# Per-node feature rows moved from the Pool engine onto ScalarE and VectorE, with staged stores to DRAM and a retimed gather schedule

A Trainium2 kernel in raw Bass, reviewed for correctness before it was run.

## The reference

~~~python
import numpy as np
import jax
import jax.numpy as jnp
def _softmax(x, axis=-1):
    return jax.nn.softmax(x, axis=axis)
def _gelu(x):
    return jax.nn.gelu(x, approximate=True)
def _silu(x):
    return jax.nn.silu(x)
def _sigmoid(x):
    return jax.nn.sigmoid(x)
def _layernorm(x, axis=-1, eps=1e-05):
    m = jnp.mean(x, axis=axis, keepdims=True)
    v = jnp.var(x, axis=axis, keepdims=True)
    return (x - m) / jnp.sqrt(v + eps)
def _scatter_add(tgt, idx, src, axis=0):
    return tgt.at[idx].add(src)
def _segment_sum(src, seg, n):
    return jax.ops.segment_sum(src, seg, n)
kernel_name = 'mk_gps_d1_gnn_r8_34b063'
def setup_inputs(seed: int=0):
    np.random.seed(seed)
    _w = jnp.asarray
    def _rec_inputs():
        import jax
        import jax.numpy as jnp
        _gk = jax.random.key(seed)
        x = -0.0002117 + 1 * jax.random.normal(jax.random.fold_in(_gk, 1), (6250, 256), jnp.float32)
        _s = jax.random.randint(jax.random.fold_in(_gk, 2), (100000,), 0, 6250, jnp.int32)
        _d = jax.random.randint(jax.random.fold_in(_gk, 3), (100000,), 0, 6250, jnp.int32)
        _loop = jnp.arange(6250, dtype=jnp.int32)
        src = jnp.concatenate([_s, _d, _loop])
        dst = jnp.concatenate([_d, _s, _loop])
        _o = jnp.argsort(dst, stable=True)
        src = src[_o]
        dst = dst[_o]
        return (x, src, dst)
    x, src, dst = _rec_inputs()
    def _L0_gnn_setup():
        import jax, jax.numpy as jnp
        import numpy as np
        N_NODES = 12500
        N_EDGES = 400000
        IN_FEAT = 256
        OUT_FEAT = 256
        EPS = 1e-12
        key = jax.random.key(seed)
        k1, k2, k3, k4, k5 = jax.random.split(key, 5)
        x = jax.random.normal(k1, (N_NODES, IN_FEAT), dtype=jnp.float32)
        W = jax.random.normal(k2, (IN_FEAT, OUT_FEAT), dtype=jnp.float32) / np.sqrt(IN_FEAT)
        b = jax.random.normal(k3, (OUT_FEAT,), dtype=jnp.float32) * 0.01
        src = jax.random.randint(k4, (N_EDGES,), 0, N_NODES, dtype=jnp.int32)
        dst = jax.random.randint(k5, (N_EDGES,), 0, N_NODES, dtype=jnp.int32)
        return {'x': x, 'W': W, 'b': b, 'src': src, 'dst': dst}
    _L0_gnn_all = _L0_gnn_setup()
    _L0_gnn_in = {k: v for k, v in _L0_gnn_all.items() if k in ('W', 'b')}
    del _L0_gnn_all
    def _L0_mix_setup():
        import jax, jax.numpy as jnp
        import numpy as np
        HEADS, DIM_HEAD = (8, 64)
        EPS = 1e-05
        def instance_norm(t):
            mu = jnp.mean(t, axis=-1, keepdims=True)
            var = jnp.mean((t - mu) ** 2, axis=-1, keepdims=True)
            return (t - mu) * jax.lax.rsqrt(var + EPS)
        key = jax.random.key(seed)
        k1, k2, k3, k4 = jax.random.split(key, 4)
        B, N, D = (8, 1024, 256)
        inner = HEADS * DIM_HEAD
        x = jax.random.normal(k1, (B, N, D), jnp.float32)
        w_qkv = jax.random.normal(k2, (3 * inner, D), jnp.float32) / np.sqrt(D).astype(np.float32)
        w_out = jax.random.normal(k3, (D, inner), jnp.float32) / np.sqrt(inner).astype(np.float32)
        b_out = 0.01 * jax.random.normal(k4, (D,), jnp.float32)
        return {'x': x, 'w_qkv': w_qkv, 'w_out': w_out, 'b_out': b_out}
    _L0_mix_all = _L0_mix_setup()
    _L0_mix_in = {k: v for k, v in _L0_mix_all.items() if k in ('w_qkv', 'w_out', 'b_out')}
    del _L0_mix_all
    def _L0_ffn_setup():
        import math
        import jax, jax.numpy as jnp
        import numpy as np
        CAPACITY_FACTOR = 1.25
        key = jax.random.key(seed)
        ks = jax.random.split(key, 5)
        B, L, D, F, E = (8, 1024, 256, 1024, 8)
        h = jax.random.normal(ks[0], (B, L, D), dtype=jnp.float32)
        gate_w = jax.random.normal(ks[1], (D, E), dtype=jnp.float32) * 0.02
        gate_b = jnp.zeros((E,), dtype=jnp.float32)
        w1 = jax.random.normal(ks[2], (E, D, F), dtype=jnp.float32) * (1.0 / math.sqrt(D))
        b1 = jnp.zeros((E, F), dtype=jnp.float32)
        w2 = jax.random.normal(ks[3], (E, F, D), dtype=jnp.float32) * (1.0 / math.sqrt(F))
        b2 = jnp.zeros((E, D), dtype=jnp.float32)
        return {'h': h, 'gate_w': gate_w, 'gate_b': gate_b, 'w1': w1, 'b1': b1, 'w2': w2, 'b2': b2}
    _L0_ffn_all = _L0_ffn_setup()
    _L0_ffn_in = {k: v for k, v in _L0_ffn_all.items() if k in ('gate_w', 'gate_b', 'w1', 'b1', 'w2', 'b2')}
    del _L0_ffn_all
    return {'x': x, 'src': src, 'dst': dst, 'L0_gnn_W': _L0_gnn_in['W'], 'L0_gnn_b': _L0_gnn_in['b'], 'L0_mix_w_qkv': _L0_mix_in['w_qkv'], 'L0_mix_w_out': _L0_mix_in['w_out'], 'L0_mix_b_out': _L0_mix_in['b_out'], 'L0_ffn_gate_w': _L0_ffn_in['gate_w'], 'L0_ffn_gate_b': _L0_ffn_in['gate_b'], 'L0_ffn_w1': _L0_ffn_in['w1'], 'L0_ffn_b1': _L0_ffn_in['b1'], 'L0_ffn_w2': _L0_ffn_in['w2'], 'L0_ffn_b2': _L0_ffn_in['b2']}
def reference(x, src, dst, L0_gnn_W, L0_gnn_b, L0_mix_w_qkv, L0_mix_w_out, L0_mix_b_out, L0_ffn_gate_w, L0_ffn_gate_b, L0_ffn_w1, L0_ffn_b1, L0_ffn_w2, L0_ffn_b2):
    import jax
    import jax.numpy as jnp
    def _L0_gnn_ref(x, W, b, src, dst):
        import jax, jax.numpy as jnp
        import numpy as np
        N_NODES = 12500
        N_EDGES = 400000
        IN_FEAT = 256
        OUT_FEAT = 256
        EPS = 1e-12
        N = x.shape[0]
        ones = jnp.ones(src.shape[0], dtype=x.dtype)
        deg_out = jnp.maximum(jax.ops.segment_sum(ones, src, num_segments=N), 1.0)
        deg_in = jnp.maximum(jax.ops.segment_sum(ones, dst, num_segments=N), 1.0)
        h = x * jax.lax.rsqrt(deg_out)[:, None]
        agg = jax.ops.segment_sum(h[src], dst, num_segments=N)
        h = agg * jax.lax.rsqrt(deg_in)[:, None]
        h = h @ W + b
        h = jax.nn.relu(h)
        nrm = jnp.maximum(jnp.linalg.norm(h, axis=1, keepdims=True), EPS)
        return h / nrm
    def _L0_mix_ref(x, w_qkv, w_out, b_out):
        import jax, jax.numpy as jnp
        import numpy as np
        HEADS, DIM_HEAD = (8, 64)
        EPS = 1e-05
        def instance_norm(t):
            mu = jnp.mean(t, axis=-1, keepdims=True)
            var = jnp.mean((t - mu) ** 2, axis=-1, keepdims=True)
            return (t - mu) * jax.lax.rsqrt(var + EPS)
        B, N, _ = x.shape
        H, Dh = (HEADS, DIM_HEAD)
        qkv = jnp.einsum('bnd,ed->bne', x, w_qkv)
        q, k, v = jnp.split(qkv, 3, axis=-1)
        def to_heads(t):
            return t.reshape(B, N, H, Dh).transpose(0, 2, 1, 3)
        q, k, v = (to_heads(q), to_heads(k), to_heads(v))
        k = instance_norm(k)
        v = instance_norm(v)
        dots = jnp.einsum('bhnd,bhne->bhde', k, v)
        out = jnp.einsum('bhnd,bhde->bhne', q, dots) / N
        out = out.transpose(0, 2, 1, 3).reshape(B, N, H * Dh)
        return jnp.einsum('bne,de->bnd', out, w_out) + b_out
    def _L0_ffn_ref(h, gate_w, gate_b, w1, b1, w2, b2):
        import math
        import jax, jax.numpy as jnp
        import numpy as np
        CAPACITY_FACTOR = 1.25
        B, L, D = h.shape
        E = gate_w.shape[1]
        T = B * L
        C = max(1, math.ceil(CAPACITY_FACTOR * T / E))
        x = h.reshape(T, D)
        logits = x @ gate_w + gate_b
        probs = jax.nn.softmax(logits, axis=-1)
        idx = jnp.argmax(probs, axis=-1)
        prb = jnp.take_along_axis(probs, idx[:, None], axis=1)[:, 0]
        one_hot = jax.nn.one_hot(idx, E, dtype=jnp.float32)
        pos = (jnp.cumsum(one_hot, axis=0) * one_hot).sum(-1).astype(jnp.int32) - 1
        kept = pos < C
        pos_safe = jnp.where(kept, pos, C)
        buf = jnp.zeros((E, C, D), dtype=h.dtype).at[idx, pos_safe].set(x, mode='drop')
        hmid = jax.nn.relu(jnp.einsum('ecd,edf->ecf', buf, w1) + b1[:, None, :])
        ybuf = jnp.einsum('ecf,efd->ecd', hmid, w2) + b2[:, None, :]
        pos_g = jnp.minimum(pos, C - 1)
        y_tok = ybuf[idx, pos_g] * (prb * kept)[:, None]
        y = y_tok.reshape(B, L, D)
        y = jnp.nan_to_num(y, nan=0.0, posinf=10000.0, neginf=-10000.0)
        return y
    xn = _layernorm(x, axis=-1)
    x = x + _L0_gnn_ref(xn, L0_gnn_W, L0_gnn_b, src, dst) + _L0_mix_ref(xn[None], L0_mix_w_qkv, L0_mix_w_out, L0_mix_b_out)[0]
    x = x + _L0_ffn_ref(_layernorm(x, axis=-1)[None], L0_ffn_gate_w, L0_ffn_gate_b, L0_ffn_w1, L0_ffn_b1, L0_ffn_w2, L0_ffn_b2)[0]
    return x
_drawn_inputs = setup_inputs
def setup_inputs(seed=0):
    import zlib
    import numpy as np
    out = dict(_drawn_inputs(seed))
    spreads = {'L0_ffn_gate_b': (0.0, 0.1), 'L0_ffn_b1': (0.0, 0.691), 'L0_ffn_b2': (0.0, 0.488)}
    factors = {'L0_gnn_b': 8.0, 'L0_mix_b_out': 4.807}
    for name, (base, spread) in spreads.items():
        noise = np.random.default_rng([zlib.crc32(name.encode()), seed]).standard_normal(out[name].shape)
        drawn = base * np.exp(spread * noise) if base else spread * noise
        out[name] = jnp.asarray(drawn.astype(out[name].dtype))
    for name, factor in factors.items():
        out[name] = (out[name] * factor).astype(out[name].dtype)
    return out
~~~

## The kernel before

This version passed the check below.

Parts that the change does not touch are left out, as marked.

~~~python
import concourse.bass as bass
import numpy as np
from concourse import mybir
from collections import namedtuple
from contextlib import ExitStack
F32 = mybir.dt.float32
F32R = mybir.dt.float32r
F16 = mybir.dt.float16
BF16 = mybir.dt.bfloat16
I32 = mybir.dt.int32
ALU = mybir.AluOpType
ACT = mybir.ActivationFunctionType
AX = mybir.AxisListType
P = 128
N = 6250
D = 256
DC = D // P
E = 206250
NB = -(-N // P)
NPAD = NB * P
LAST = N - (NB - 1) * P
EP = -(-E // P)
TAIL = E - (P - 1) * EP
HT = 32
NBE = NB + NB % 2
LOW = 64
HIGH = NPAD // LOW
HS = -(-EP // HT)
NT = HS * HT
HBUF = 2
HFIRST = 4
HLEAD = 1
ROW = 125
NROW = E // ROW
SC = 15
SP_ = NROW // SC
assert ROW * NROW == E and SC * SP_ == NROW and EP >= TAIL > 0
SLOT = 64
TILES = P // 2
CHUNK = 16
CG = CHUNK // 4
CHUNKS = TILES // CHUNK
GROUP = 4
SLOTS = TILES // GROUP
RING = 4
XMAX = E // SLOT + 1
H = 8
DH = 64
INNER = H * DH
IC = INNER // P
NE = 8
FF = 1024
FC = FF // P
CAP = -(-5 * N // (4 * NE))
CT = -(-CAP // P)
CROWS = CT * P
CLAST = CAP - (CT - 1) * P
CEVEN = -(-CAP // 2) * 2
HSCALE = 2048.0
TOKW = 2 * D
NQ = NB // 2
EPS = 1e-5
KV_C = 22
H_LATE = {KV_C: (21, 22, 23, *range(24, 35)), KV_C + 1: (*range(35, 40), *range(9)), NQ: (9, 10, 11, *range(40, NB))}
H_POOL = range(12, 21)
N_LATE = sum(len(t) for t in H_LATE.values())
H_TILES = 3
N_TILES = N_LATE - len(H_LATE[NQ]) + H_TILES
HPLACES = (0, 2)
assert HFIRST + HBUF + HBUF * KV_C + HLEAD == HS and KV_C + 2 == NQ
assert sorted((*H_POOL, *(t for ts in H_LATE.values() for t in ts))) == [*range(NB)]
assert all(t < 2 * q + 2 for q, ts in H_LATE.items() for t in ts)
G_PAIR, G_FIRST = 5, 3
EB = 7
ROW_PAIR = 3
assert 0 < NB % ROW_PAIR and 2 + NB // ROW_PAIR < KV_C
assert NB % EB == 0
KSTEP = 256.0
MIX_STEPS = 6
FIN_STEPS = MIX_STEPS + 1
GROUP_STEPS = 17
ROUTES = ((0, 8), (8, 15), (15, 21), (21, 23))
assert all(a[1] == b[0] for a, b in zip(ROUTES, ROUTES[1:])) and ROUTES[-1][1] == NQ - 1
ROUTE_W = 2 * max(b - a for a, b in ROUTES)
TINY = 1e-30
DG = D + NE
GROUPS = ((0, CT // 2), (CT // 2, CT // 4), (CT // 2 + CT // 4, CT - CT // 2 - CT // 4))
UPS = len(GROUPS) * FC
Y_STEPS = 2
NY = 4
NH = 4
XB = 6
GATHERED = (7, 13, 19)
GB = 2 * len(GATHERED)
GROUNDS = 36
OVER = 2
OVER_AT, OVER_IDX, OVER_ROWS_AT = 30, 8, 30
OVER_MARKS, OVER_SUMS, OVER_COPY = 16, 8, 5
GACC = 2
GSPACE = 24
GATHER_AT, GATHER_STEP = 2.5, 0.15
SCATTER_EACH, SCATTER_BLOCK = 3, 5
HG = 7
H_GROUPS = (3, 4, 0, 2, 5, 6, 1)
DENSE = [b for b in range(NB) if b // 2 not in GATHERED]
AT_POS = {b: p for p, b in enumerate(DENSE)}
assert NB % HG == 0 and HG * D <= 2048 and GROUNDS % GACC == 0 and GROUNDS <= SLOT
ROWS_LATE = {1: 2, 2: 3}
def finish_starts():
    starts = []
    for q in range(NQ - 1):
        ready = 0 if q in GATHERED else (AT_POS[2 * q + 1] + 2) * SLOTS
        starts.append(max([ready] + [s + GSPACE for s in starts[-1:]]))
    assert all(s % CG == 0 for s in starts) and all(starts[q] - starts[q - 1] == GSPACE for q in GATHERED)
    assert starts[NQ - 2] + 2 * SLOTS == len(DENSE) * SLOTS
    return starts
def build(nc, x, src, dst, gnn_w, gnn_b, w_qkv, w_out, b_out, gate_w, gate_b, w1, b1, w2, b2, out):
    ctx = ExitStack()
    def sb(name, shape, dt=F32):
        return ctx.enter_context(nc.sbuf_tensor(name, shape, dt))
    def sem(name):
        return ctx.enter_context(nc.semaphore(name))
    def dram(name, shape, dt=F32):
        return nc.dram_tensor(name, shape, dt, kind="Internal").ap()
# ... lines 125 to 130 left out
    def room(stack, name, shape, dt=F32):
        return stack.enter_context(nc.sbuf_tensor(name, shape, dt, side="right"))
# ... lines 133 to 145 left out
    ATN = NB * P // 2
    AT = [reg_a[:, k * ATN:(k + 1) * ATN].bitcast(F16).rearrange("p (h d) -> p h d", h=NB) for k in range(2)]
    HIN, LON = CHUNK * 2 * NB // 2, CHUNK * P // 2
# ... lines 149 to 156 left out
    WN = DC * FF
# ... lines 158 to 160 left out
    GXN = CT * TOKW
# ... lines 162 to 177 left out
    o = 2 * NT
    hi_i, lo_i = (reg_c[:, o + k * NT:o + (k + 1) * NT].bitcast(I32) for k in range(2))
    assert 2 * NT <= HBUF * (LOW + HIGH) * HT // 2
    oh_lo, oh_hi = [], []
    for _ in range(HBUF):
        oh_lo.append(reg_c[:, o:o + LOW * HT // 2].bitcast(F16).rearrange("p (t v) -> p t v", t=HT))
        o += LOW * HT // 2
        oh_hi.append(reg_c[:, o:o + HIGH * HT // 2].bitcast(F16).rearrange("p (t v) -> p t v", t=HT))
        o += HIGH * HT // 2
    next_row, next_col, fold = reg_c[:, o:o + P], reg_c[:, o + P:o + 2 * P], reg_c[:, o + 2 * P:o + 2 * P + LOW]
    o += 3 * P
    assert o <= 8832
    lo_ring = [reg_c[:, k * LON:(k + 1) * LON].bitcast(F16).rearrange("p (t v) -> p t v", t=CHUNK)
               for k in range(RING + 1)]
    o = (RING + 1) * LON
    h_left = reg_c[:, o:o + 2 * D].rearrange("p (m d) -> p m d", m=2)
    xn2_hl = reg_c[:, o:o + 2 * D].bitcast(F16).rearrange("p (l m d) -> p l m d", l=2, m=2)
    o += 2 * D
    key_t = [reg_c[:, o + k * SLOT:o + (k + 1) * SLOT].bitcast(F16).rearrange("p (w j) -> p w j", w=2) for k in range(2)]
    o += 2 * SLOT
    x_keys = reg_c[:, o:o + SLOT].bitcast(F16).rearrange("p (w j) -> p w j", w=2)
    o += SLOT
    kT_all = [reg_c[:, o + 2 * k * SLOT:o + 2 * (k + 1) * SLOT].bitcast(F16).rearrange("p (w t u) -> p w t u", w=2, u=2)
              for k in range(3)]
    kT, x_kT = kT_all[0:2], kT_all[2]
    o += 6 * SLOT
    x_src, x_lo = (reg_c[:, o + j * SLOT:o + (j + 1) * SLOT].bitcast(I32) for j in range(2))
    o += 2 * SLOT
    key_i = reg_c[:, o:o + 2 * SLOT].bitcast(I32).rearrange("p (w j) -> p w j", w=2)
    o += 2 * SLOT
    def route_room(n):
# ... lines 209 to 292 left out
    OG = GB * OVER
# ... lines 294 to 339 left out
    bank = [ctx.enter_context(nc.psum_tensor(f"bank{k}", [P, 512], F32)) for k in range(8)]
# ... lines 341 to 364 left out
    consts, x_in, w_in, pool_c = sem("consts"), [sem(f"x_in{g}") for g in range(4)], sem("w_in"), sem("pool_c")
    w_in2, wkv_in = sem("w_in2"), sem("wkv_in")
    head_set, head_cnt, row_set, rows_in = (
        sem("head_set"), sem("head_cnt"), sem("row_set"), sem("rows_in"))
    rows_ok, sums_set = sem("rows_ok"), sem("sums_set")
    edge_set, end_ready, degin_set, degT_ready, more_set, more_out = (
        sem(n) for n in ("edge_set", "end_ready", "degin_set", "degT_ready", "more_set", "more_out"))
    slots_in, key_int = sem("slots_in"), sem("key_int")
    hi_set, hist_out, deg_ready = sem("hi_set"), sem("hist_out"), sem("deg_ready")
    wT_ready, wT_out = sem("wT_ready"), sem("wT_out")
    hot_ready, hot_used, hist_done = sem("hot_ready"), sem("hot_used"), sem("hist_done")
    deg_rt, deg_ok = sem("deg_rt"), sem("deg_ok")
    deg_set = sem("deg_set")
    ln_act, ln_var, ln_rec, ln_bias, xn_set = (sem(n) for n in ("ln_act", "ln_var", "ln_rec", "ln_bias", "xn_set"))
    edge_pool = sem("edge_pool")
    h_hi, h_lo, h_pool = sem("h_hi"), sem("h_lo"), sem("h_pool")
    dve_pre, gw_in = sem("dve_pre"), sem("gw_in")
    xnT_set, hw_ready, hw_out = sem("xnT_set"), sem("hw_ready"), sem("hw_out")
    passed, base_set, kv_v = sem("passed"), sem("base_set"), sem("kv_v")
    key_set, key_ready, key_out, tiles_set, tile_ready, tile_out = (
        sem(n) for n in ("key_set", "key_ready", "key_out", "tiles_set", "tile_ready", "tile_out"))
    agg_done, agg_out = sem("agg_done"), sem("agg_out")
    h_stored, idx_set, acc_out = sem("h_stored"), sem("idx_set"), sem("acc_out")
    x_done = sem("x_done")
    either = [sem(f"round_or_gather{n}") for n in range(9)]
    x_pool, x_in_s, x_dve, x_key, x_keyT, x_keyT_out, x_tiles, x_tile, x_tile_out = either
    acc_in = [[either[m * GACC + k] for k in range(GACC)] for m in range(2)]
    over_src_in, over_row_in, over_pe, over_set, sparse_dve = either[4:9]
    kvT_ready, kvT_out, xnT_st = sem("kvT_ready"), sem("kvT_out"), sem("xnT_st")
    kv_ready, kv_sq, k_out, kv_dve, kv_root, v_out, dots_done = (
        sem(n) for n in ("kv_ready", "kv_sq", "k_out", "kv_dve", "kv_root", "v_out", "dots_done"))
    wkv_prep, mix_prep = sem("wkv_prep"), sem("mix_prep")
    WKV = {n: i + 1 for i, n in enumerate((
        "sq_set", "n2_ready", "norm_set", "norm_rt"))}
    unit_set, unit_hi, unit_lo = sem("unit_set"), sem("unit_hi"), sem("unit_lo")
    MIX = {n: i + 1 for i, n in enumerate((
# ... lines 401 to 458 left out
    XG = [(0, 4), (4, 20), (24, 24)]
    starts = finish_starts()
    gs_of = [g_s if q in (0, NQ - 2, NQ - 1) or q % 2 == 0 else g_alt for q in range(NQ)]
    KEYS_AT, MIX_AT = 2, 9
    GroupAt = namedtuple("GroupAt", "choose exps count route")
    GROUP_AT = GroupAt(0, 6, 8, 8)
    group_pos = [-(-(starts[q1 - 1] + 2 * SLOTS) // SLOTS) for _, q1 in ROUTES[:-1]]
    gs_of = [g_s if q in (0, NQ - 2, NQ - 1) or q % 2 == 0 else g_alt for q in range(NQ)]
    KEYS_AT, MIX_AT = 2, 9
    GroupAt = namedtuple("GroupAt", "choose exps count route")
    GROUP_AT = GroupAt(0, 6, 8, 8)
# ... lines 470 to 472 left out
    def active(p, s):
        at = p * SLOTS + s
        return [(q, at - starts[q]) for q in range(NQ - 1) if 0 <= at - starts[q] < 2 * SLOTS]
    def main_phase(eng, gnn, prepare, first, second, tail, sparse, group, ahead=None):
        def blocks(with_rounds):
            for b in range(3):
# ... lines 479 to 541 left out
    def last_block(b):
        return fixed(b, NB - 1)
    def h_tiles(q, half):
        first = sum(len(t) for p, t in H_LATE.items() if p < q)
        cut = H_TILES if q == NQ else len(H_LATE[q]) // 2
# ... lines 547 to 579 left out
    def _(sp):
# ... lines 581 to 590 left out
        for g, (t, n) in enumerate(XG):
# ... lines 592 to 594 left out
            sp.dma_start(xn_all[:, t:t + n, :],
                         x[t * P:(t + n) * P, :].rearrange("(t p) d -> p t d", p=P)).then_inc(x_in[g], 16)
        sp.dma_start(xn_all[0:LAST, NB - 1, :], x[(NB - 1) * P:N, :]).then_inc(x_in[3], 16)
        sp.dma_start(src_pad[0:E].rearrange("(p j) -> p j", p=SP_), src.rearrange("(p j) -> p j", p=SP_)
                     ).then_inc(pad_src, 16)
# ... lines 600 to 607 left out
        sp.dma_start(gate_b_bc[:, :], gate_b.rearrange("(a d) -> a d", a=1).to_broadcast([P, NE])).then_inc(w_in2, 16)
        def pair_rows(rows, q):
            first, n = q * (2 * P), 2 * P
            if blocks_of(q) == 1:
# ... lines 612 to 679 left out
    def _(pool):
        g = nc.gpsimd
        g.memset(src_raw[:, TAIL:NT], NPAD - 1).then_inc(pads_set, 1)
        g.memset(xn_all[:, NB - 1, :], 0.0).then_inc(pads_set, 1)
        g.memset(head_raw[:, SC:SC + 1], NPAD - 1).then_inc(pads_set, 1)
        g.iota(iota_v[:, :], pattern=[[1, P]], base=0, channel_multiplier=0,
# ... lines 686 to 734 left out
        g.tensor_copy(utri16[:, :], utri[:, :]).then_inc(consts, 1)
        g.tensor_scalar(less16[:, :], ident[:, :], -1.0 / HSCALE, None, ALU.mult).then_inc(consts, 1)
        pool.wait_ge(row_set, 1)
        dst_table = dst.rearrange("(n r) -> n r", r=ROW)
        src_table = src_pad.rearrange("(n a) -> n a", a=1)
        n_edge = [0]
        def chain(ins):
            n_edge[0] += 1
            ins.then_inc(edge_pool, 1)
# ... lines 744 to 788 left out
                at = edge_0[:, ds(b, 1)]
                g.tensor_copy(x_at[:, :], at).then_inc(x_pool, 1)
                pool.wait_ge(x_pool, r * 3 + 1)
                apart(pool)
                g.tensor_scalar(x_next[:, :], x_at[:, :], float(SLOT), float(E), ALU.add, ALU.min).then_inc(x_pool, 1)
                pool.wait_ge(x_pool, r * 3 + 2)
                apart(pool)
                g.tensor_copy(at, x_next[:, :])
                g.tensor_copy(x_idx[:, :], x_next[:, :]).then_inc(x_pool, 1)
                pool.wait_ge(x_pool, r * 3 + 3)
                apart(pool)
                g.indirect_dma_start(out=x_src[:, :], out_offset=None, in_=src_table,
                                     in_offset=bass.IndirectOffsetOnAxis(ap=x_idx[:, 0:1], axis=0)
                                     ).then_inc(x_in_s, 16)
            more_rounds(pool, rounds, work)
        def h_part(tiles):
            for t in tiles:
                left = h_left[:, t % 2, :]
                chain(g.tensor_scalar(left, xn_all[:, t, :], deg_rs[:, t:t + 1], None, ALU.mult))
                chain(g.tensor_copy(h_all[:, 0, t, :], left))
                g.tensor_tensor(h_all[:, 1, t, :], left, h_all[:, 0, t, :], ALU.subtract).then_inc(h_pool, 1)
                if t > H_POOL[0]:
                    pool.wait_ge(h_pool, t - H_POOL[0])
        chain(g.memset(b_out_at, 0.0))
        for half in range(2):
            chain(g.memset(b_out_at[half * 64:half * 64 + 1, :], HSCALE))
        pool.wait_ge(deg_ok, 1)
        pool.wait_ge(hw_out, H_POOL[-1] + 1)
        h_part(H_POOL)
        pool.wait_ge(end_ready, 1)
        pool.wait_ge(more_out, 1)
        def gnn(b, k, fin, with_rounds=True):
            if with_rounds and not fixed(b, 0):
                more(b - 1, rounds_of(pool, b - 1))
        n_scattered = [0]
        def scatter_next():
            b = n_scattered[0]
            n_scattered[0] += 1
            i = next(i for i, (q0, q1) in enumerate(ROUTES) if b < 2 * q1)
            if b == 2 * ROUTES[i][0]:
                pool.wait_ge(slot_hot, i + 1)
            if b == 0:
                pool.wait_ge(slots_clear, 16)
            scatter(b)
        def routed_at(p):
            return 2 * sum(q1 - q0 for (q0, q1), at in zip(ROUTES[:-1], group_pos) if at + 1.5 <= p)
        def scatter(b):
            g.indirect_dma_start(out=slot_rows, out_offset=bass.IndirectOffsetOnAxis(ap=slot_row[:, b:b + 1], axis=0),
                                 in_=token[:, b, :], in_offset=None, bounds_check=NE * CROWS - 1, oob_is_err=False
                                 ).then_inc(placed, 16)
        def group(i):
            pool.wait_ge(slot_hot, i + 1)
            if i == 0:
                pool.wait_ge(slots_clear, 16)
            for b in range(2 * ROUTES[i][0], 2 * ROUTES[i][1]):
                scatter(b)
        def tail():
            more(NB - 1, rounds_of(pool, NB - 1))
            group(len(ROUTES) - 1)
        def sparse():
            rows = h_rows.rearrange("(p t) d -> p t d", t=NB)
            pool.wait_ge(h_pool, len(H_POOL))
            stored = 0
            for ready, groups in ((26, H_GROUPS[0:4]), (N_LATE, H_GROUPS[4:])):
                pool.wait_ge(h_lo, ready)
                for t0 in (HG * i for i in groups):
                    g.dma_start(out=rows[:, t0:t0 + HG, :], in_=h_all[:, 0, t0:t0 + HG, :]).then_inc(h_stored, 16)
                stored += 16 * len(groups)
                pool.wait_ge(h_stored, stored)
                for t0 in (HG * i for i in groups):
                    g.dma_start(out=rows[:, t0:t0 + HG, :], in_=h_all[:, 1, t0:t0 + HG, :], accum_op=ALU.add
                                ).then_inc(h_stored, 16)
                stored += 16 * len(groups)
            pool.wait_ge(h_stored, stored)
            landed = [[0] * GACC for m in range(2)]
            def over_edges():
                pool.wait_ge(over_set, 3)
                for n in range(GB * OVER):
                    g.indirect_dma_start(out=over_src[:, n:n + 1], out_offset=None, in_=src_table,
                                         in_offset=bass.IndirectOffsetOnAxis(ap=over_edge[:, n:n + 1], axis=0)
                                         ).then_inc(over_src_in, 16)
            def over_fetch(i):
                pool.wait_ge(over_set, 4)
                if i:
                    pool.wait_ge(over_row_in, 16 * 2 * OVER * i)
                for m in range(2):
                    for c in range(OVER):
                        n = (2 * i + m) * OVER + c
# ... lines 877 to 924 left out
        def low_w1(e):
            pool.wait_ge(w1_hi_set, e + 1)
            apart(pool)
            g.tensor_tensor(w1_lo[:, :, :], w1_raw, w1_hi[:, :, :].bitcast(F32), ALU.subtract).then_inc(w1_lo_set, 1)
        for e in range(2):
            take_list(e, e)
# ... lines 931 to 990 left out
    def _(act):
# ... lines 992 to 999 left out
        def weights_out(n):
            act.wait_ge(wT_ready, max(n + 1, 4))
            ps = wT_ps[n]
            if n < 4:
# ... lines 1004 to 1036 left out
        def high_T(q, k):
# ... lines 1038 to 1040 left out
            a.activation(turned[k][:, 0, 0:w, :], kvT_ps[:, 0:w * D].rearrange("p (m d) -> p m d", m=w), ACT.Copy,
                         scale=HSCALE).then_inc(kvT_out, 1)
        def low_T(q, k):
            w = blocks_of(q)
            act.wait_ge(kvT_ready, q * 2 + 2)
            a.activation(turned[k][:, 1, 0:w, :], kvT_ps[:, 0:w * D].rearrange("p (m d) -> p m d", m=w), ACT.Copy,
                         scale=HSCALE).then_inc(xnT_set, 1)
        def kv_squares(q, m):
            act.wait_ge(kv_ready, 2 if fixed(q, 0) and m == 0 else q * 4 + 2 * m + 1)
# ... lines 1050 to 1052 left out
            a.activation(sq[:, m, H:2 * H, 0:DH], kv_ps[m][1][:, :].rearrange("p (h d) -> p h d", d=DH), ACT.Square,
                         scale=HSCALE ** -2).then_inc(kv_sq, 1)
        def kv_copies(q, m):
            a.activation(k_sb[:, m, :], kv_ps[m][0][:, :], ACT.Copy, scale=HSCALE ** -2).then_inc(k_out, 1)
            act.wait_ge(hw_ready, q * 2 + m + 1)
            apart(act)
            a.activation(node_rows(q * 2 + m), hw_ps, ACT.Copy).then_inc(hw_out, 1)
        def kv_roots(q, m):
            act.wait_ge(kv_dve, q * 2 + m + 1)
# ... lines 1062 to 1070 left out
        def row_sums(b, n):
            act.wait_ge(rows_ok, b + n)
            apart(act)
            for j in range(n):
                row = dst_rows[:, ds(b + j, 1), :].rearrange("p a r -> p (a r)")
                a.activation(row, row.bitcast(I32), ACT.Sign, bias=node_2[:, ds(b + j, 1)], scale=-2.0,
                             accum_out=row_less[:, ds(b + j, 1)]).then_inc(sums_set, 1)
        def kv_pair(q, k, rows=0):
            nxt, stat = after(q, 1), after(q, 2)
            kv_squares(q, 0)
# ... lines 1081 to 1102 left out
        def roots():
            act.wait_ge(deg_set, 1)
            a.activation(deg_sd[:, :], deg[:, :], ACT.Sqrt, scale=HSCALE ** 2).then_inc(deg_rt, 1)
            act.wait_ge(degin_set, 2)
            a.activation(in_sd[:, :], rin[:, :], ACT.Sqrt, scale=HSCALE ** 2).then_inc(deg_rt, 1)
        def h_high(q, half):
            for _, t in h_tiles(q, half):
                act.wait_ge(hw_out, t + 1)
                a.activation(h_all[:, 0, t, :], xn_all[:, t, :], ACT.Copy, scale=deg_rs[:, t:t + 1]).then_inc(h_hi, 1)
        def late_pair(q, k):
            kv_pair(q, k)
            if q == KV_C:
                act.wait_ge(deg_ok, 1)
                act.wait_ge(edge_set, NB // EB)
            if q != NQ - 1:
                h_high(q, 0)
            h_high(q, 1)
        def early_steps():
# ... lines 1121 to 1143 left out
            act.wait_ge(unit_set, 3)
            a.activation(gw_hl[:, 0], gw_f, ACT.Copy, scale=HSCALE).then_inc(unit_hi, 1)
            ln_means(1)
            ln_vars(1)
            for g in range(1, 4):
                act.wait_ge(x_in[g], 16)
        early_steps()
        kv_pair(0, 0)
        full = NB // ROW_PAIR
        with act.Fori(0, full // 2) as i:
            kv_pair(i * 2 + 1, 1, ROW_PAIR)
            kv_pair(i * 2 + 2, 0, ROW_PAIR)
        kv_pair(full + 1, 1, NB % ROW_PAIR)
        with act.Fori(full // 2 + 1, KV_C // 2) as i:
            for k in range(2):
                kv_pair(i * 2 + k, k)
        for i in range(KV_C, NQ + 1):
            late_pair(i, i % 2)
        act.wait_ge(h_lo, N_TILES)
        act.wait_ge(h_pool, 1)
        def tile_evac(k, s, bk):
            return a.activation(AT[k].rearrange("p h (w t) -> p h w t", w=2)[:, :, :, s * GROUP:(s + 1) * GROUP],
                                tile_ps[bk][:, 0:GROUP * 2 * NB].rearrange("p (t w h) -> p h w t", w=2, t=GROUP), ACT.Copy)
        def more(b, k, rounds):
            def work(r):
                act.wait_ge(x_keyT, r + 1)
                apart(act)
                a.activation(x_kT, twice(key_ps), ACT.Copy).then_inc(x_keyT_out, 1)
                for s in range(SLOTS):
                    act.wait_ge(x_tile, r * SLOTS + s + 1)
                    apart(act)
                    tile_evac(k, s, 0).then_inc(x_tile_out, 1)
            more_rounds(act, rounds, work)
        def gnn(b, k, fin, with_rounds=True):
            if fixed(b, 1):
                act.wait_ge(h_pool, len(H_POOL))
                act.wait_ge(more_out, 1)
                act.wait_ge(deg_ok, 2)
            for s in range(SLOTS):
                act.wait_ge(tile_ready, b * SLOTS + s + 1)
                apart(act)
                tile_evac(k, s, s % len(tile_ps)).then_inc(tile_out, 1)
                if s == 2 and not last_block(b):
                    key_evac(b + 1, 1 - k)
                if fin:
                    fin(s)
            if not fixed(b, 0):
                more(b - 1, 1 - k, rounds_of(act, b - 1) if with_rounds else None)
        def prepare(b, s):
            if (b, s) == (0, 9):
                act.wait_ge(mix_prep, MIX["r_ready"])
# ... lines 1195 to 1206 left out
            if (b, s) == (2, 8):
                act.wait_ge(mix_prep, MIX["mix_unit"])
                a.activation(mix_hl[:, 0], mix_f, ACT.Copy, scale=HSCALE).then_inc(mix_prep, 1)
        def first(q, s, gs=None):
            w, o = blocks_of(q), fin_of(q)
# ... lines 1212 to 1222 left out
        def second(q, s):
# ... lines 1224 to 1227 left out
            if s == 4:
                act.wait_ge(fin_xn2, q + 1)
                a.activation(o.xn2_hl[:, 0, 0:w, :], o.tok[:, 0:w, 0:D], ACT.Copy, scale=HSCALE).then_inc(fin_xn2_hi, 1)
            if s == 11:
                act.wait_ge(fin_xn2T, q + 1)
                a.activation(o.xn2T[:, :, 0:w, :], o.tp_ps[:, :, 0:w, :], ACT.Copy).then_inc(fin_xn2T_out, 1)
        def group(i):
            w = 2 * (ROUTES[i][1] - ROUTES[i][0])
            act.wait_ge(route_d, i + 1)
# ... lines 1237 to 1329 left out
    def _(pe):
        t_ = nc.tensor
        def transpose2(out_ps, rows):
            for c in range(DC):
                ins = t_.transpose(out_ps[:, c * P:(c + 1) * P], rows[:, c * P:(c + 1) * P], ident[:, :])
# ... lines 1335 to 1416 left out
        HALVES = ((0, 0), (0, 1), (1, 0))
        def thirds(out_ps, m, right, left=xnT_t, begun=False):
            for n, (lx, lw) in enumerate(HALVES):
                for c in range(DC):
# ... lines 1421 to 1430 left out
        def hw_rows(q, k, m):
            if fixed(q, 0) and m == 0:
                pe.wait_ge(unit_lo, 3)
            else:
                pe.wait_ge(hw_out, q * 2 + m)
            thirds(hw_ps, m, lambda l, c: gw_hl[:, l, c, :], turned[k]).then_inc(hw_ready, 1)
        def kv_sums(q, m):
# ... lines 1438 to 1557 left out
        def gnn_slot(b, k, s, fin, with_rounds):
            if s % CG == 0:
                pe.wait_ge(tiles_set, b * CHUNKS + (s // CG + 1))
            pe.wait_ge(tile_out, b * SLOTS + (s + 1))
            apart(pe)
            build(s // CG, s, s % len(tile_ps)).then_inc(tile_ready, 1)
            if s == 2 and not last_block(b):
                fin(-1)
                block_keys(b + 1, 1 - k)
            if not fixed(b, 0) and sum_part(s):
                if s == 1:
                    pe.wait_ge(tile_out, b * SLOTS + len(tile_ps))
                    apart(pe)
                    pe.wait_ge(agg_out, b)
                    apart(pe)
                    if fixed(b, 1):
                        pe.wait_ge(h_lo, N_LATE)
                        pe.wait_ge(h_pool, len(H_POOL))
                ins = sum_up(1 - k, sum_part(s), True, not with_rounds)
                if s == SLOTS - 1 and not with_rounds:
                    ins.then_inc(agg_done, 1)
            fin(s)
        def gnn(b, k, fin, with_rounds=True):
            for s in range(SLOTS):
                gnn_slot(b, k, s, fin, with_rounds)
            if not fixed(b, 0) and with_rounds:
                more(b - 1, 1 - k, rounds_of(pe, b - 1))
        def first(q, s):
            w, o = blocks_of(q), fin_of(q)
            if s == 6:
                if fixed(q, 0):
                    pe.wait_ge(mix_prep, MIX["mix_set"])
                elif not fixed(q, NQ):
                    pe.wait_ge(gate_out, q)
                pe.wait_ge(xT_ld, (q + 1) * 16)
                for m in range(w):
                    t_.matmul(o.mix_ps[:, m, :], b_out_at, b_out_hl, start=True, stop=False)
                    ins = thirds(o.mix_ps[:, m, :], m, lambda l, c: mix_hl[:, l, c, 0:D], o.xnT, True)
                ins.then_inc(fin_mix, 1)
        def second(q, s):
            w, o = blocks_of(q), fin_of(q)
            if s == 10:
                pe.wait_ge(fin_xn2_lo, q + 1)
                for l in range(2):
                    for m in range(w):
                        for c in range(DC):
                            at = slice(c * P, (c + 1) * P)
                            ins = t_.transpose(o.tp_ps[:, l, m, at], o.xn2_hl[:, l, m, at], ident16[:, :])
                ins.then_inc(fin_xn2T, 1)
            if s == 13:
# ... lines 1608 to 1616 left out
                ins.then_inc(fin_gate, 1)
        def group(i, keys=None):
            w = 2 * (ROUTES[i][1] - ROUTES[i][0])
            pe.wait_ge(key_out, min(keys or 2 * ROUTES[i][1] + 3, NB))
# ... lines 1621 to 1674 left out
        def sparse():
# ... lines 1676 to 1705 left out
            for p in range(3, len(DENSE)):
                b = p + GB
                for s in range(SLOTS):
# ... lines 1709 to 1711 left out
                    def fin(place_):
                        if place_ < 0 and p in (4, 5):
                            pe.wait_ge(over_set, p - 2)
                        if place_ < 0 and p - 1 in group_pos:
                            pe.wait_ge(slot_hot, group_pos.index(p - 1) + 1)
                    gnn_slot(b, p % 2, s, fin, False)
                    if s == GROUP_AT.count and p in group_pos:
# ... lines 1719 to 1723 left out
                    for q, at in active(p, s):
                        if at == MIX_AT:
                            first(q, 6)
                        if at == SLOTS + 10 and q + 1 in GATHERED:
                            pe.wait_ge(over_set, 6 + 2 * GATHERED.index(q + 1))
                        if at >= SLOTS:
                            second(q, at - SLOTS)
# ... lines 1731 to 1790 left out
    def _(dve):
# ... lines 1792 to 1826 left out
        def early_steps():
            wkv_heads = wkv_f.rearrange("p c (h d) -> p c h d", d=DH)
            for s in range(HFIRST + HLEAD):
# ... lines 1830 to 1834 left out
                if s == 2:
# ... lines 1836 to 1841 left out
                    v_.tensor_scalar(kv_max, kv_max, TINY, None, ALU.max)
                    v_.tensor_scalar(norm_bc[:, :], gw_n2, TINY, None, ALU.max).then_inc(wkv_prep, 1)
                    ln_scale(0)
                if s == 3:
# ... lines 1846 to 1852 left out
                    for h in range(2):
                        dve.wait_ge(unit_hi, h + 1)
                        v_.scalar_tensor_tensor(wkv_hl[:, 1, :, head_cols(h)], wkv_f[:, :, head_cols(h)], HSCALE,
                                                wkv_hl[:, 0, :, head_cols(h)], ALU.mult, ALU.subtract).then_inc(unit_lo, 1)
                    v_.tensor_scalar(kv_eps, kv_eps, EPS * DH, None, ALU.mult)
                    link(v_.reciprocal(gw_inv, norm_bc[:, :]))
# ... lines 1859 to 1916 left out
        def block_ends():
            dve.wait_ge(end_ready, 1)
            v_.tensor_tensor(deg_in[:, :], end_ps, edge_0[:, 0:NB], ALU.subtract).then_inc(degin_set, 1)
            dve.wait_ge(degin_set, 1)
            v_.tensor_scalar(rin[:, :], deg_in[:, :], 1.0, None, ALU.max).then_inc(degin_set, 1)
            v_.tensor_scalar(deg_k[:, :], deg_in[:, :], KSTEP, -KSTEP / 2, ALU.mult, ALU.add).then_inc(degin_set, 1)
        def keys(b, k, n=None):
# ... lines 1924 to 1931 left out
        def rounds():
# ... lines 1933 to 1941 left out
            link(v_.tensor_scalar(most_i[:, :], most_i[:, :], SLOT.bit_length() - 1, None, ALU.logical_shift_right))
            v_.tensor_scalar(more_r[:, :], most_i[:, :], -1.0, 0.0, ALU.add, ALU.max).then_inc(more_set, 1)
        def degrees(k):
            if k == 0:
# ... lines 1946 to 1949 left out
            if k == 2:
                dve.wait_ge(deg_ready, 1)
                dve.wait_ge(end_ready, 1)
                v_.tensor_scalar(deg[:, :], deg_ps, 1.0, None, ALU.max).then_inc(deg_set, 1)
                block_ends()
            if k == 3:
                dve.wait_ge(deg_rt, 1)
                v_.reciprocal(deg_rs[:, :], deg_sd[:, :]).then_inc(deg_ok, 1)
                keys_begin()
        def keys_begin():
            dve.wait_ge(deg_rt, 2)
            v_.reciprocal(rin[:, :], in_sd[:, :]).then_inc(deg_ok, 1)
            dve.wait_ge(slots_in, 16 * NB)
            dve.wait_ge(base_set, 4)
            dve.wait_ge(consts, 20)
            dve.wait_ge(degin_set, 3)
            keys(0, 0)
            dve.wait_ge(deg_ok, 1)
        def chunk(k, c, ring):
            g0 = c * CHUNK
            marks(lo_ring[ring], iota_v[:, :], kT[k][:, 0, g0:g0 + CHUNK, :], ALU.is_equal)
            return marks(hi_ring[ring], iota_h[:, :], kT[k][:, 1, g0:g0 + CHUNK, :], ALU.is_equal)
        def late_pair(q, _):
# ... lines 1973 to 1990 left out
            if q == NQ:
# ... lines 1992 to 1994 left out
                h_low(q, 1)
        def h_low(q, half):
            for n, t in h_tiles(q, half):
                dve.wait_ge(h_hi, n + 1)
                v_.scalar_tensor_tensor(h_all[:, 1, t, :], xn_all[:, t, :], deg_rs[:, t:t + 1], h_all[:, 0, t, :],
                                        ALU.mult, ALU.subtract).then_inc(h_lo, 1)
        def mix_input():
            dve.wait_ge(dots_done, NB + 2)
# ... lines 2003 to 2064 left out
        def gathered(i, q, gs):
# ... lines 2066 to 2075 left out
            for m in range(2):
                dve.wait_ge(sparse_dve, added[m])
                v_.scalar_tensor_tensor(gs[:, m, :], acc[i % 2][m][0], rin[:, 2 * q + m:2 * q + m + 1], norm_bc[:, :],
                                        ALU.mult, ALU.mult).then_inc(acc_out, 1)
        def gather_rows(i, chain):
            b = 2 * GATHERED[i]
            shape = [P, 2, SLOT]
# ... lines 2083 to 2207 left out
        def second(q, c, sparse=False):
# ... lines 2209 to 2220 left out
            if c == 1:
                dve.wait_ge(fin_xn2_hi, q + 1)
                v_.scalar_tensor_tensor(o.xn2_hl[:, 1, 0:w, :], o.tok[:, 0:w, 0:D], HSCALE, o.xn2_hl[:, 0, 0:w, :],
                                        ALU.mult, ALU.subtract).then_inc(fin_xn2_lo, 1)
            if c == 3:
                assert n[0] == FIN_STEPS, n
# ... lines 2227 to 2234 left out
        def group_choose(i):
# ... lines 2236 to 2247 left out
            group_step(v_.tensor_reduce(out=top, in_=log, op=ALU.max, axis=AX.X))
            v_.tensor_tensor(diff, log, each(top), ALU.subtract).then_inc(route_d, 1)
            dve.wait_ge(route_d, i + 1)
            group_step(v_.scalar_tensor_tensor(eq, diff, 0.0, wide(rev_8[:, :]), ALU.is_equal, ALU.mult))
# ... lines 2252 to 2277 left out
        def last_choose():
# ... lines 2279 to 2284 left out
            link(v_.tensor_reduce(out=top, in_=logits_, op=ALU.max, axis=AX.X))
            v_.tensor_tensor(diff, logits_, top.unsqueeze(2).to_broadcast([P, w, NE]), ALU.subtract).then_inc(route_d, 1)
            dve.wait_ge(route_d, p + 1)
            link(v_.scalar_tensor_tensor(eq, diff, 0.0, wide(rev_8[:, :]), ALU.is_equal, ALU.mult))
# ... lines 2289 to 2315 left out
        def add_slots():
# ... lines 2317 to 2319 left out
            v_.tensor_tensor(halves_, slot_tab.rearrange("p c w -> p w c"),
                             inv_ps.rearrange("p (w c) -> p w c", w=2), ALU.add).then_inc(inv_added, 1)
        def group(i):
            group_choose(i)
            group_route(i)
# ... lines 2325 to 2388 left out
        n_inv = [len(ROUTES) * GROUP_STEPS]
        def chain(ins):
            n_inv[0] += 1
            ins.then_inc(slot_dve, 1)
# ... lines 2393 to 2400 left out
        def low_rows(e, ps):
            for p in ps:
                at = slice(p * 2 * P, (p + 1) * 2 * P)
                dve.wait_ge(xT_hi_set, e * XG2 + p + 1)
                v_.tensor_tensor(xT_lo[:, :, at], bank[XB + p % 2][:, :].rearrange("p (c n) -> p c n", c=DC),
                                 xT_hi[:, :, at].bitcast(F32), ALU.subtract).then_inc(xT_lo_set, 1)
        dve.sem_inc(hid_lo_set, NH)
        dve.sem_inc(y_read, 2)
        low_rows(0, (0,))
        dve.wait_ge(w1_hi_set, 1)
        v_.tensor_tensor(w1_lo[:, :, :], w1_raw, w1_hi[:, :, :].bitcast(F32), ALU.subtract).then_inc(w1_lo_set, 1)
        low_rows(0, (1,))
        def expert(e, k, more):
            count = filled(e, dve)
            def low_hidden(g):
                at = columns(g)
                for f in range(FC):
                    dve.wait_ge(hid_hi_set, e * UPS + g * FC + f + 1)
                    v_.tensor_tensor(hid_lo[:, f, at], hid_full[f % NH][:, 0:at.stop - at.start],
                                     hid_hi[:, f, at].bitcast(F32), ALU.subtract).then_inc(hid_lo_set, 1)
                    if fixed(e, 0) and g == 0 and f in ROWS_LATE:
                        low_rows(0, (ROWS_LATE[f],))
                    if g == 0 and f in (1, 3):
                        half = slice((f // 2) * (FC // 2), (f // 2 + 1) * (FC // 2))
                        dve.wait_ge(w2_hi_set, e + 1)
                        v_.tensor_tensor(w2_lo[:, half, :], w2_raw[:, half, :], w2_hi[:, half, :].bitcast(F32),
                                         ALU.subtract).then_inc(w2_lo_set, 1)
            def fix(c):
                t = e * CT + c
# ... lines 2430 to 2475 left out
_INS = ['x', 'src', 'dst', 'L0_gnn_W', 'L0_gnn_b', 'L0_mix_w_qkv', 'L0_mix_w_out', 'L0_mix_b_out',
        'L0_ffn_gate_w', 'L0_ffn_gate_b', 'L0_ffn_w1', 'L0_ffn_b1', 'L0_ffn_w2', 'L0_ffn_b2']
def kernel(**inputs):
# ... lines 2479 to 2483 left out
    for name in _INS:
        a = _np.ascontiguousarray(inputs[name])
        arrays[f"in_{name}"] = a
        args.append(nc.dram_tensor(f"in_{name}", a.shape, mybir.dt.from_np(a.dtype), kind="ExternalInput").ap())
    args.append(nc.dram_tensor("out_0", (N, D), F32, kind="ExternalOutput").ap())
# ... lines 2489 to 2492 left out
~~~

## The change

The Pool engine used to make nine of the 49 scaled feature tiles (`H_POOL`), which delayed its own stores and gathers. The change gives those tiles to the ScalarE/VectorE high/low pipeline in `H_LATE`, so Pool only stores finished groups. Stores are issued in three stages as groups become ready, using `h_hi` for the high halves and `h_lo` for the low halves. The gather schedule constants are moved earlier to match, and the bias selector gets its own semaphore in place of `h_pool`.

~~~diff
--- before.py
+++ after.py
@@ -60,16 +60,16 @@
 TOKW = 2 * D
 NQ = NB // 2
 EPS = 1e-5
 KV_C = 22
-H_LATE = {KV_C: (21, 22, 23, *range(24, 35)), KV_C + 1: (*range(35, 40), *range(9)), NQ: (9, 10, 11, *range(40, NB))}
-H_POOL = range(12, 21)
+H_LATE = {KV_C: (*range(21, 35),), KV_C + 1: (*range(35, 40), *range(9)), NQ: (*range(9, 21), *range(40, NB))}
+H_ORDER = [t for ts in H_LATE.values() for t in ts]
 N_LATE = sum(len(t) for t in H_LATE.values())
-H_TILES = 3
+H_TILES = 4
 N_TILES = N_LATE - len(H_LATE[NQ]) + H_TILES
 HPLACES = (0, 2)
 assert HFIRST + HBUF + HBUF * KV_C + HLEAD == HS and KV_C + 2 == NQ
-assert sorted((*H_POOL, *(t for ts in H_LATE.values() for t in ts))) == [*range(NB)]
+assert sorted(H_ORDER) == [*range(NB)]
 assert all(t < 2 * q + 2 for q, ts in H_LATE.items() for t in ts)
 G_PAIR, G_FIRST = 5, 3
 EB = 7
 ROW_PAIR = 3
@@ -93,16 +93,16 @@
 GATHERED = (7, 13, 19)
 GB = 2 * len(GATHERED)
 GROUNDS = 36
 OVER = 2
-OVER_AT, OVER_IDX, OVER_ROWS_AT = 30, 8, 30
+OVER_AT, OVER_IDX, OVER_ROWS_AT = 40, 8, 30
 OVER_MARKS, OVER_SUMS, OVER_COPY = 16, 8, 5
 GACC = 2
 GSPACE = 24
-GATHER_AT, GATHER_STEP = 2.5, 0.15
+GATHER_AT, GATHER_STEP = 1.0, 0.15
 SCATTER_EACH, SCATTER_BLOCK = 3, 5
 HG = 7
-H_GROUPS = (3, 4, 0, 2, 5, 6, 1)
+H_STAGES = ((3, 4), (0,), (1, 2, 5, 6))
 DENSE = [b for b in range(NB) if b // 2 not in GATHERED]
 AT_POS = {b: p for p, b in enumerate(DENSE)}
 assert NB % HG == 0 and HG * D <= 2048 and GROUNDS % GACC == 0 and GROUNDS <= SLOT
 ROWS_LATE = {1: 2, 2: 3}
@@ -189,9 +189,8 @@
     assert o <= 8832
     lo_ring = [reg_c[:, k * LON:(k + 1) * LON].bitcast(F16).rearrange("p (t v) -> p t v", t=CHUNK)
                for k in range(RING + 1)]
     o = (RING + 1) * LON
-    h_left = reg_c[:, o:o + 2 * D].rearrange("p (m d) -> p m d", m=2)
     xn2_hl = reg_c[:, o:o + 2 * D].bitcast(F16).rearrange("p (l m d) -> p l m d", l=2, m=2)
     o += 2 * D
     key_t = [reg_c[:, o + k * SLOT:o + (k + 1) * SLOT].bitcast(F16).rearrange("p (w j) -> p w j", w=2) for k in range(2)]
     o += 2 * SLOT
@@ -376,9 +375,9 @@
     deg_rt, deg_ok = sem("deg_rt"), sem("deg_ok")
     deg_set = sem("deg_set")
     ln_act, ln_var, ln_rec, ln_bias, xn_set = (sem(n) for n in ("ln_act", "ln_var", "ln_rec", "ln_bias", "xn_set"))
     edge_pool = sem("edge_pool")
-    h_hi, h_lo, h_pool = sem("h_hi"), sem("h_lo"), sem("h_pool")
+    h_hi, h_lo, b_out_marked = sem("h_hi"), sem("h_lo"), sem("b_out_marked")
     dve_pre, gw_in = sem("dve_pre"), sem("gw_in")
     xnT_set, hw_ready, hw_out = sem("xnT_set"), sem("hw_ready"), sem("hw_out")
     passed, base_set, kv_v = sem("passed"), sem("base_set"), sem("kv_v")
     key_set, key_ready, key_out, tiles_set, tile_ready, tile_out = (
@@ -800,22 +799,11 @@
                 g.indirect_dma_start(out=x_src[:, :], out_offset=None, in_=src_table,
                                      in_offset=bass.IndirectOffsetOnAxis(ap=x_idx[:, 0:1], axis=0)
                                      ).then_inc(x_in_s, 16)
             more_rounds(pool, rounds, work)
-        def h_part(tiles):
-            for t in tiles:
-                left = h_left[:, t % 2, :]
-                chain(g.tensor_scalar(left, xn_all[:, t, :], deg_rs[:, t:t + 1], None, ALU.mult))
-                chain(g.tensor_copy(h_all[:, 0, t, :], left))
-                g.tensor_tensor(h_all[:, 1, t, :], left, h_all[:, 0, t, :], ALU.subtract).then_inc(h_pool, 1)
-                if t > H_POOL[0]:
-                    pool.wait_ge(h_pool, t - H_POOL[0])
         chain(g.memset(b_out_at, 0.0))
         for half in range(2):
-            chain(g.memset(b_out_at[half * 64:half * 64 + 1, :], HSCALE))
-        pool.wait_ge(deg_ok, 1)
-        pool.wait_ge(hw_out, H_POOL[-1] + 1)
-        h_part(H_POOL)
+            g.memset(b_out_at[half * 64:half * 64 + 1, :], HSCALE).then_inc(b_out_marked, 1)
         pool.wait_ge(end_ready, 1)
         pool.wait_ge(more_out, 1)
         def gnn(b, k, fin, with_rounds=True):
             if with_rounds and not fixed(b, 0):
@@ -846,20 +834,23 @@
             more(NB - 1, rounds_of(pool, NB - 1))
             group(len(ROUTES) - 1)
         def sparse():
             rows = h_rows.rearrange("(p t) d -> p t d", t=NB)
-            pool.wait_ge(h_pool, len(H_POOL))
             stored = 0
-            for ready, groups in ((26, H_GROUPS[0:4]), (N_LATE, H_GROUPS[4:])):
-                pool.wait_ge(h_lo, ready)
-                for t0 in (HG * i for i in groups):
-                    g.dma_start(out=rows[:, t0:t0 + HG, :], in_=h_all[:, 0, t0:t0 + HG, :]).then_inc(h_stored, 16)
-                stored += 16 * len(groups)
+            def made(group):
+                return 1 + max(H_ORDER.index(tile) for tile in range(HG * group, HG * group + HG))
+            for groups in H_STAGES:
+                for i in groups:
+                    at = slice(HG * i, HG * i + HG)
+                    pool.wait_ge(h_hi, made(i))
+                    g.dma_start(out=rows[:, at, :], in_=h_all[:, 0, at, :]).then_inc(h_stored, 16)
+                    stored += 16
                 pool.wait_ge(h_stored, stored)
-                for t0 in (HG * i for i in groups):
-                    g.dma_start(out=rows[:, t0:t0 + HG, :], in_=h_all[:, 1, t0:t0 + HG, :], accum_op=ALU.add
-                                ).then_inc(h_stored, 16)
-                stored += 16 * len(groups)
+                for i in groups:
+                    at = slice(HG * i, HG * i + HG)
+                    pool.wait_ge(h_lo, made(i))
+                    g.dma_start(out=rows[:, at, :], in_=h_all[:, 1, at, :], accum_op=ALU.add).then_inc(h_stored, 16)
+                    stored += 16
             pool.wait_ge(h_stored, stored)
             landed = [[0] * GACC for m in range(2)]
             def over_edges():
                 pool.wait_ge(over_set, 3)
@@ -1159,9 +1150,8 @@
                 kv_pair(i * 2 + k, k)
         for i in range(KV_C, NQ + 1):
             late_pair(i, i % 2)
         act.wait_ge(h_lo, N_TILES)
-        act.wait_ge(h_pool, 1)
         def tile_evac(k, s, bk):
             return a.activation(AT[k].rearrange("p h (w t) -> p h w t", w=2)[:, :, :, s * GROUP:(s + 1) * GROUP],
                                 tile_ps[bk][:, 0:GROUP * 2 * NB].rearrange("p (t w h) -> p h w t", w=2, t=GROUP), ACT.Copy)
         def more(b, k, rounds):
@@ -1175,9 +1165,9 @@
                     tile_evac(k, s, 0).then_inc(x_tile_out, 1)
             more_rounds(act, rounds, work)
         def gnn(b, k, fin, with_rounds=True):
             if fixed(b, 1):
-                act.wait_ge(h_pool, len(H_POOL))
+                act.wait_ge(h_lo, N_LATE)
                 act.wait_ge(more_out, 1)
                 act.wait_ge(deg_ok, 2)
             for s in range(SLOTS):
                 act.wait_ge(tile_ready, b * SLOTS + s + 1)
@@ -1571,9 +1561,8 @@
                     pe.wait_ge(agg_out, b)
                     apart(pe)
                     if fixed(b, 1):
                         pe.wait_ge(h_lo, N_LATE)
-                        pe.wait_ge(h_pool, len(H_POOL))
                 ins = sum_up(1 - k, sum_part(s), True, not with_rounds)
                 if s == SLOTS - 1 and not with_rounds:
                     ins.then_inc(agg_done, 1)
             fin(s)
@@ -1585,8 +1574,9 @@
         def first(q, s):
             w, o = blocks_of(q), fin_of(q)
             if s == 6:
                 if fixed(q, 0):
+                    pe.wait_ge(b_out_marked, 2)
                     pe.wait_ge(mix_prep, MIX["mix_set"])
                 elif not fixed(q, NQ):
                     pe.wait_ge(gate_out, q)
                 pe.wait_ge(xT_ld, (q + 1) * 16)
~~~

## The check

The check is the build for the chip, then a run in the instruction-level simulator with its race detector on. The run must end, and the outputs must be finite and agree with the reference within bounds. The ways it can end:

A. it passes
B. a data race: two accesses to the same memory (SBUF, PSUM or DRAM) that nothing orders, a PSUM bank conflict among them
C. a semaphore race: a wait that different increments can meet, or an increment or clear that is not ordered with a wait and can change what the wait sees
D. deadlock or hang: instructions wait on each other for ever, whether the build finds the cycle, the simulator stops, or the run times out
E. NaN or inf turns up in an output or on the way
F. wrong values: finite, but they differ from the reference by more than the check allows
G. a read of memory that was never written or still holds another tile's data, or an access out of bounds
H. the build refuses the kernel: no space, an operand or instruction that the hardware rules do not allow, or a check of the builder such as low-precision accumulation
I. the chip stops the program with an error

## The review, before the run

**Aliasing under `AT` (the most delicate place).** ScalarE's waits on `h_pool` must have protected something. `AT[0]` is `reg_a[:, 0:ATN]` with ATN = 49·64 = 3136 words, and one `xn_all` tile is 256 words. If `xn_all` shares `reg_a`, `AT[0]` covers tiles 0 to 12.25 and `AT[1]` covers tiles 12.25 to 24.5. The base of `xn_all` is not shown, but the numbers fit the old waits exactly.

- Block 0: the old `h_pool >= 1` covered tile 12. `H_ORDER` now places tiles 21–34 at 0–13, 35–39 at 14–18, 0–8 at 19–27, 9–20 at 28–39 and 40–48 at 40–48. Tile 12 has index 31, so it is done at `h_lo` = 32. N_TILES = 49 − 21 + 4 = 32, and `act.wait_ge(h_lo, N_TILES)` covers tiles 0–12. Raising `H_TILES` to 4 is what makes this work.
- Block 1: `AT[1]` needs tiles 12–24, the last of which finishes at count 40. `act.wait_ge(h_lo, N_LATE)` waits for 49.

**Deadlock through that new wait.** `h_low(q, 1)` for NQ sits in VectorE's `late_pair`. ScalarE issues every `h_high` before its own `h_lo` wait. PE already needed `h_lo` at N_LATE in block 1. No cycle appears.

**Producers.** `h_high` waits for `hw_out` t+1, which ScalarE itself raises, and for `deg_ok` and `edge_set` from KV_C on. VectorE waits `h_hi` n+1. The assertion `t < 2 * q + 2` holds for the new lists: at most 34 < 46, 39 < 48 and 48 < 50. The arithmetic for tiles 12–20 is that of the other tiles, so numerics are safe.

**PE read of `h_all`.** Dropping `h_pool` is safe. `h_lo >= 49` implies every low write, and VectorE waited on `h_hi`, so every high write is implied too.

**Pool stores.** `made(i)` gives 7, 14, 26, 33, 40, 42 and 49 for groups 3, 4, 0, 1, 2, 5 and 6. Each high DMA waits `h_hi` and each accumulating DMA waits `h_lo`.
- The `h_stored` waits are 32, 80, 160 and 224. Each equals everything issued so far, so partial completions of several DMAs cannot satisfy one early.
- A group's accumulate starts only after its plain write has landed. Groups touch disjoint rows. The total of 14·16 = 224 matches all seven groups.

**`b_out_at`.** The zero fill stays in `chain`. The two one-row writes are on disjoint partitions (0 and 64), and each raises `b_out_marked` once. PE waits for 2 at its first use, under `fixed(q, 0)`, beside the existing `mix_set` wait. Later uses follow in PE order.

**Pool's dropped waits on `deg_ok` and `hw_out`.** `x_src` lies in `reg_c` over the old histogram marks. Pool still waits `more_out`. `rounds` appears to use `deg_in`, made in `block_ends` after `deg_ready`, which would keep the marks' last PE read ordered. In the sparse path `h_hi` implies `deg_ok`.

**`h_left` removal.** It shared its offset with `xn2_hl`, and `o` advances once, so no later offset moves.

**Gather schedule.** 2.5 + 0.15·30 = 7.0 and 1.0 + 0.15·40 = 7.0, so `OVER_AT` keeps its estimated position.
- With 2·36·3 = 216 gathers, event 40 is inside group 0. The group's row fetch, if `OVER_ROWS_AT` counts rounds, falls at event 60, after `over_edges`.
- If 30 were a gather count, `over_fetch` would wait for `over_set` 4 before the edges were fetched, and the run would hang. The old equal values of 30 make that reading unlikely.
- The first route scatter moves to about event 130. It needs `slot_hot` 1 near position 19, while group 1's gathers are needed at position 26.5. No cycle.

The place that deserves the least trust is the set of regions behind the removed `h_pool` waits, followed by the units of `OVER_AT`.

Chances: A 0.85, B 0.05, C 0.01, D 0.05, E 0.005, F 0.015, G 0.01, H 0.01, I 0.005.

Forecast: A

## The result

The version passed the check.

## An earlier try

An earlier version of this change failed with a data race:

~~~text
RaceCondition: Single-core race (core 0)
READ(reg_d) without proper synchronization with prior op WRITE(reg_d) which is Pool instruction #168, but this READ is only synchronized with Pool instructions through #160.
Prior Instruction I-718 :  PL Memset out=[dt.float16@reg_d_set+6272:[[6656, 128], [1, 128]]] mode=Const constant=0  update:S[edge_pool]++1
Current Instruction I-20996 :  PE Matmult wait:S[xT_ld]>=16 out=[dt.float32@bank7_set:[[512, 128], [1, 256]]] in=[dt.float16@reg_d_set+6400:[[6656, 128], [1, 256]], dt.float16@reg_d_set+6272:[[6656, 128], [1, 128]]] start_tensor_calc=True stop_tensor_calc=False tile_size=(128, 128) tile_position=(0, 0) 
~~~

From that version to this one:

~~~diff
--- before.py
+++ after.py
@@ -370,19 +370,19 @@
         sem(n) for n in ("edge_set", "end_ready", "degin_set", "degT_ready", "more_set", "more_out"))
     slots_in, key_int = sem("slots_in"), sem("key_int")
     hi_set, hist_out, deg_ready = sem("hi_set"), sem("hist_out"), sem("deg_ready")
     wT_ready, wT_out = sem("wT_ready"), sem("wT_out")
     hot_ready, hot_used, hist_done = sem("hot_ready"), sem("hot_used"), sem("hist_done")
     deg_rt, deg_ok = sem("deg_rt"), sem("deg_ok")
     deg_set = sem("deg_set")
     ln_act, ln_var, ln_rec, ln_bias, xn_set = (sem(n) for n in ("ln_act", "ln_var", "ln_rec", "ln_bias", "xn_set"))
     edge_pool = sem("edge_pool")
-    h_hi, h_lo = sem("h_hi"), sem("h_lo")
+    h_hi, h_lo, b_out_marked = sem("h_hi"), sem("h_lo"), sem("b_out_marked")
     dve_pre, gw_in = sem("dve_pre"), sem("gw_in")
     xnT_set, hw_ready, hw_out = sem("xnT_set"), sem("hw_ready"), sem("hw_out")
     passed, base_set, kv_v = sem("passed"), sem("base_set"), sem("kv_v")
     key_set, key_ready, key_out, tiles_set, tile_ready, tile_out = (
         sem(n) for n in ("key_set", "key_ready", "key_out", "tiles_set", "tile_ready", "tile_out"))
     agg_done, agg_out = sem("agg_done"), sem("agg_out")
     h_stored, idx_set, acc_out = sem("h_stored"), sem("idx_set"), sem("acc_out")
     x_done = sem("x_done")
     either = [sem(f"round_or_gather{n}") for n in range(9)]
@@ -796,19 +796,19 @@
                 g.tensor_copy(x_idx[:, :], x_next[:, :]).then_inc(x_pool, 1)
                 pool.wait_ge(x_pool, r * 3 + 3)
                 apart(pool)
                 g.indirect_dma_start(out=x_src[:, :], out_offset=None, in_=src_table,
                                      in_offset=bass.IndirectOffsetOnAxis(ap=x_idx[:, 0:1], axis=0)
                                      ).then_inc(x_in_s, 16)
             more_rounds(pool, rounds, work)
         chain(g.memset(b_out_at, 0.0))
         for half in range(2):
-            chain(g.memset(b_out_at[half * 64:half * 64 + 1, :], HSCALE))
+            g.memset(b_out_at[half * 64:half * 64 + 1, :], HSCALE).then_inc(b_out_marked, 1)
         pool.wait_ge(end_ready, 1)
         pool.wait_ge(more_out, 1)
         def gnn(b, k, fin, with_rounds=True):
             if with_rounds and not fixed(b, 0):
                 more(b - 1, rounds_of(pool, b - 1))
         n_scattered = [0]
         def scatter_next():
             b = n_scattered[0]
             n_scattered[0] += 1
@@ -1569,18 +1569,19 @@
         def gnn(b, k, fin, with_rounds=True):
             for s in range(SLOTS):
                 gnn_slot(b, k, s, fin, with_rounds)
             if not fixed(b, 0) and with_rounds:
                 more(b - 1, 1 - k, rounds_of(pe, b - 1))
         def first(q, s):
             w, o = blocks_of(q), fin_of(q)
             if s == 6:
                 if fixed(q, 0):
+                    pe.wait_ge(b_out_marked, 2)
                     pe.wait_ge(mix_prep, MIX["mix_set"])
                 elif not fixed(q, NQ):
                     pe.wait_ge(gate_out, q)
                 pe.wait_ge(xT_ld, (q + 1) * 16)
                 for m in range(w):
                     t_.matmul(o.mix_ps[:, m, :], b_out_at, b_out_hl, start=True, stop=False)
                     ins = thirds(o.mix_ps[:, m, :], m, lambda l, c: mix_hl[:, l, c, 0:D], o.xnT, True)
                 ins.then_inc(fin_mix, 1)
         def second(q, s):
~~~

## Why

**The bias selector `b_out_at`: the place that did break.** Pool writes it with three memsets, and PE reads it in `t_.matmul(o.mix_ps[:, m, :], b_out_at, b_out_hl, start=True, stop=False)`.

Before the change, Pool ran `h_part(H_POOL)` after those memsets, and that raised `h_pool`. PE waited `pe.wait_ge(h_pool, len(H_POOL))` in block 1 at `s == 1`. In PE's `sparse()`, which uses `active(p, s)`, `starts[0]` is (1 + 2)·16 = 48, so `first(0, 6)` comes at position 3, slot 9, later in PE's order. A wait that named the `h_all` tiles therefore also ordered the selector.

The earlier try dropped `h_pool` and put nothing in its place for this buffer. The detector reported the zero fill, `PL Memset` #168 with `update:S[edge_pool]++1`, against a PE matmul "only synchronized with Pool instructions through #160".

The passing version raises `b_out_marked` on each of the two one-row memsets and adds `pe.wait_ge(b_out_marked, 2)` under `fixed(q, 0)`. Two increments meet a threshold of 2. Later trips follow in PE's own order. The zero fill still goes through `chain`, whose last lines are left out; the pass shows that PE's wait now covers it. A threshold of 1 would leave the second row's write, on partition 64, uncovered (not run).

**Tiles under `AT[0]` and `AT[1]`.** One `AT` is 49·128/2 = 3136 words, and one `xn_all` tile is 256 words. If `xn_all` starts where `reg_a` does, `AT[0]` ends inside tile 12 and `AT[1]` inside tile 24.

- Block 0: tile 12 has index 31 in `H_ORDER`, so VectorE is done with it at `h_lo` = 32. `N_TILES` is 49 − 21 + 4 = 32. With `H_TILES` left at 3 the threshold would be 31, and this wait would no longer cover VectorE's read of tile 12 (not run).
- Block 1: tiles 13 to 20 finish at count 40. `act.wait_ge(h_lo, N_LATE)` waits for 49. Deleting the old `h_pool` wait there without this line would leave 32 as the last `h_lo` threshold shown on ScalarE (not run).

The base of `xn_all` is in lines left out, so this overlap is an inference from the sizes and from the old waits.

**No cycle from the new ScalarE waits.** ScalarE issues all of `late_pair(KV_C..NQ)`, and with it the late `h_high` calls shown, before `act.wait_ge(h_lo, N_TILES)`. VectorE's `h_low` waits only on `h_hi`.

**PE's read of `h_all`.** `pe.wait_ge(h_lo, N_LATE)` covers the low halves. Each `h_low` first waits `dve.wait_ge(h_hi, n + 1)`, so the high halves are covered through VectorE.

**Pool's stores.** `made` gives 7, 14, 26, 33, 40, 42 and 49 for groups 3, 4, 0, 1, 2, 5 and 6. High stores wait on `h_hi`, and accumulating stores wait on `h_lo`. The `h_stored` waits are 32, 80, 160 and 224, each the full amount issued so far, so no early partial completion of a later DMA can satisfy them. An accumulate therefore never overlaps the plain store of its own group. A wait for less than the full amount would lose that (not run).

**Gather schedule.** 2.5 + 0.15·30 and 1.0 + 0.15·40 are both 7.0, so if `OVER_AT` counts gathers, it keeps its place. The lines that use these constants are left out. The pass shows that the run ended, but not whether it went through this schedule.

**Not settled.** It is not shown whether the run took the dense path, the sparse path or any extra rounds. It is not shown why the earlier try's PE knew Pool exactly through #160.

## On a chip

The pass does not show that the change is faster, and nothing shown measures it. The Trainium skill's page "DMA: Bandwidth & Descriptors" warns that a write landing inside an accumulating DMA's read-modify-write is lost; the code's `h_stored` waits at the full issued amount meet that rule, but no chip run is shown.

## The review in hindsight

The forecast was right. The review asked what ScalarE's removed `h_pool` waits had protected. It did not tie `b_out_at` to PE's removed wait, but it checked the new semaphore: "each raises `b_out_marked` once. PE waits for 2 at its first use", and this is the order that the earlier try lacked when it raced. It also recomputed `N_TILES` as 32 against tile 12's index 31, and took the `h_lo` wait in block 1 to 49 against a need of 40.

It named "the set of regions behind the removed `h_pool` waits" as least trusted, and the earlier race lies there.

One step is thin.

## What to carry to other kernels

When a semaphore is deleted, list every earlier read and write by the engine that raised it, not only the buffer it is named after. The earlier try raced on a constant whose memsets had come before the deleted increments. When work moves to another engine's queue, recompute each threshold from the new order of completion. When several DMAs in flight at once share one semaphore, wait for the full amount issued: the Trainium skill's page "DMA: Bandwidth & Descriptors" explains that a later one's early completions can fill a smaller count.
